# A change to a kernel

A Trainium2 kernel in Tile. Each change is traced through the code before it is run; then its result is given, and at the end why.

## The inputs

From the reference program:

~~~python
kernel_name = 'mk_conv_seq_d2_conv_nchw512_64207e'
def setup_inputs(seed: int = 0):
    np.random.seed(seed)
    _w = jnp.asarray
    def _rec_inputs():
        import jax
        import jax.numpy as jnp
        _gk = jax.random.key(seed)
        x = -0.0002928 + 1 * jax.random.normal(jax.random.fold_in(_gk, 1), (8, 512, 32, 32), jnp.float32)
        return x
    x = _rec_inputs()
    def _L0_conv_setup():
        import jax, jax.numpy as jnp
        import numpy as np
        GROUPS = 8
        N_HEADS = 8
        EPS = 1e-05
        key = jax.random.key(seed)
        ks = jax.random.split(key, 3)
        B, C, H, W = (8, 512, 32, 32)
        x = jax.random.normal(ks[0], (B, C, H, W), dtype=jnp.float32)
        qkv_w = jax.random.normal(ks[1], (3 * C, C), dtype=jnp.float32) * (1.0 / np.sqrt(C))
        proj_w = jax.random.normal(ks[2], (C, C), dtype=jnp.float32) * (1.0 / np.sqrt(C))
        return {'x': x, 'norm_gamma': jnp.ones((C,), jnp.float32), 'norm_beta': jnp.zeros((C,), jnp.float32), 'qkv_w': qkv_w, 'qkv_b': jnp.zeros((3 * C,), jnp.float32), 'proj_w': proj_w, 'proj_b': jnp.zeros((C,), jnp.float32)}
    _L0_conv_all = _L0_conv_setup()
    _L0_conv_in = {k: v for k, v in _L0_conv_all.items() if k in ('norm_gamma', 'norm_beta', 'qkv_w', 'qkv_b', 'proj_w', 'proj_b', )}
    del _L0_conv_all
    def _L1_conv_setup():
        import jax, jax.numpy as jnp
        import numpy as np
        EPS = 1e-05
        GROUPS = 8
        NUM_HEADS = 8
        def _group_norm(x, w, b):
            B, C, H, W = x.shape
            xg = x.reshape(B, GROUPS, -1)
            mean = xg.mean(axis=-1, keepdims=True)
            var = xg.var(axis=-1, keepdims=True)
            xn = ((xg - mean) * jax.lax.rsqrt(var + EPS)).reshape(B, C, H, W)
            return xn * w[None, :, None, None] + b[None, :, None, None]
        key = jax.random.key(seed)
        ks = jax.random.split(key, 6)
        C = 512
        s = 1.0 / np.sqrt(C)
        return {'x': jax.random.normal(ks[0], (8, C, 32, 32), dtype=jnp.float32), 'gn_w': jnp.ones((C,), jnp.float32), 'gn_b': jnp.zeros((C,), jnp.float32), 'wq': jax.random.normal(ks[1], (C, C), jnp.float32) * s, 'bq': jnp.zeros((C,), jnp.float32), 'wk': jax.random.normal(ks[2], (C, C), jnp.float32) * s, 'bk': jnp.zeros((C,), jnp.float32), 'wv': jax.random.normal(ks[3], (C, C), jnp.float32) * s, 'bv': jnp.zeros((C,), jnp.float32), 'wp': jax.random.normal(ks[4], (C, C), jnp.float32) * s, 'bp': jnp.zeros((C,), jnp.float32)}
    _L1_conv_all = _L1_conv_setup()
    _L1_conv_in = {k: v for k, v in _L1_conv_all.items() if k in ('gn_w', 'gn_b', 'wq', 'bq', 'wk', 'bk', 'wv', 'bv', 'wp', 'bp', )}
    del _L1_conv_all
    return {
        "x": x,
        "L0_conv_norm_gamma": _L0_conv_in["norm_gamma"],
        "L0_conv_norm_beta": _L0_conv_in["norm_beta"],
        "L0_conv_qkv_w": _L0_conv_in["qkv_w"],
        "L0_conv_qkv_b": _L0_conv_in["qkv_b"],
        "L0_conv_proj_w": _L0_conv_in["proj_w"],
        "L0_conv_proj_b": _L0_conv_in["proj_b"],
        "L1_conv_gn_w": _L1_conv_in["gn_w"],
        "L1_conv_gn_b": _L1_conv_in["gn_b"],
        "L1_conv_wq": _L1_conv_in["wq"],
        "L1_conv_bq": _L1_conv_in["bq"],
        "L1_conv_wk": _L1_conv_in["wk"],
        "L1_conv_bk": _L1_conv_in["bk"],
        "L1_conv_wv": _L1_conv_in["wv"],
        "L1_conv_bv": _L1_conv_in["bv"],
        "L1_conv_wp": _L1_conv_in["wp"],
        "L1_conv_bp": _L1_conv_in["bp"],
    }
~~~

## The kernel

This version passes the check below. Parts that the changes do not touch are left out, as marked.

~~~python
from collections import deque
from contextlib import ExitStack
import concourse.bass as bass
import concourse.tile as tile
from concourse import mybir
from concourse._compat import with_exitstack
from concourse.masks import make_identity
F32 = mybir.dt.float32
I32 = mybir.dt.int32
AF = mybir.ActivationFunctionType
ALU = mybir.AluOpType
AX = mybir.AxisListType
ET = mybir.EngineType
PSUM = bass.MemoryType.PSUM
DRAM = bass.MemoryType.DRAM
P = 128
B, C, H, W = 8, 512, 32, 32
S = H * W
NH = 8
HD = C // NH
GROUPS = 8
EPS = 1e-5
SCALE = HD ** -0.5
NC = C // P
NT = S // P
HALF = S // 2
HP = NH // 2
NVEC = 6 * NC
GAMMA, BETA, BQ, BK, BP, BV = (i * NC for i in range(6))
SUM_LIMIT = 1e10
LEAD = 2
RP = 32
NQ = P // RP
CH = C // 2
A11, S3, A12, A22, S1, S2, S4 = range(7)
NW = 7
K, V, Q, O = range(4)
FACTOR = {1: A11, 2: A12, 3: S4, 4: A22, 5: S1, 6: S2, 7: S3}
ORDER = (1, 5, 6, 2, 7, 3, 4)
OUTER = (1, 2, 6, 5, 7, 3, 4)
QT = HALF // 2
RING = 8
BLOCK = {1: (0, 0), 2: (0, 1), 4: (1, 1)}
class Env:
    def vec(self, layer, which, cc):
        at = layer * NVEC + which + cc
        return self.vec_sb[:, at : at + 1]
def make_constants(nc, const, env, vecs):
    env.vec_sb = const.tile([P, 2 * NVEC], F32, name="vec_sb")
    env.load_vecs = lambda: nc.sync.dma_start(env.vec_sb, vecs)
    gsize = C // GROUPS
    env.blk = const.tile([P, P], F32, name="blk")
    nc.gpsimd.memset(env.blk, 0.0)
    for g in range(P // gsize):
        sl = slice(g * gsize, (g + 1) * gsize)
        nc.gpsimd.memset(env.blk[sl, sl], 1.0 / gsize)
    env.neg_half = const.tile([P, NC], F32, name="neg_half")
    nc.gpsimd.memset(env.neg_half, -0.5)
# ... lines 59 to 62 left out
):
    nc = tc.nc
    xpool = ctx.enter_context(tc.tile_pool(name="xpool", bufs=2))
    acts = ctx.enter_context(tc.tile_pool(name="acts", bufs=1))
    epool = ctx.enter_context(tc.tile_pool(name="epool", bufs=LEAD + 3))
    apool = ctx.enter_context(tc.tile_pool(name="apool", bufs=2))
    small = ctx.enter_context(tc.tile_pool(name="small", bufs=2))
    dram = ctx.enter_context(tc.tile_pool(name="dram", bufs=2, space=DRAM))
    ring = ctx.enter_context(tc.tile_pool(name="ring", bufs=RING))
    wdram = ctx.enter_context(tc.tile_pool(name="wdram", bufs=1, space=DRAM))
    ps, turns = {}, [0]
    out_bias = acts.tile([P, 2, NC], F32, name="out_bias")
    out_step = acts.tile([P, 2, 2], F32, name="out_step")
    bias_step = acts.tile([P, 2, 2, 2], F32, name="bias_step")
    lmax = acts.tile([RP, 2, RP], F32, name="lmax")
    nc.gpsimd.memset(lmax, 1.0)
    rmax = acts.tile([RP, 2, RP], F32, name="rmax")
    nc.gpsimd.memset(rmax, 1.0)
    jobs = [(b0 + i, layer) for b0 in range(0, B, 2) for layer in range(2) for i in range(2)]
    xs = {}
    todo = []
    clock = [0.0]
    def later(delay, fn):
        todo.append((clock[0] + delay, fn))
    def advance(us):
        clock[0] += us
        due = [t for t in todo if t[0] <= clock[0]]
        for t in due:
            todo.remove(t)
            t[1]()
    def banks(half, use):
        if half in ps:
            ps.pop(half)[0].__exit__(None, None, None)
        turns[0] += 1
        guard = tc.tile_pool(
            name=f"ps{half}_{turns[0]}", bufs=2 if use == "two" else 1, space=PSUM,
            side=("left", "right")[half], reuse_waits="tile",
        )
        ps[half] = (guard, guard.__enter__())
    def two_banks(tag, name):
        return ps[0 if tag == "sc" else 1][1].tile([P, 2, HALF], F32, tag=tag, name=name)
    def bank(half, tag, name):
        return ps[half][1].tile([P, HALF], F32, tag=tag, name=name)
    def raw_block(layer, which, i, j):
        if which == O:
            w, at = wp[layer], 0
        else:
            w, at = wqkv[layer], {Q: 0, K: C, V: 2 * C}[which]
        cols = slice(at + i * CH, at + (i + 1) * CH)
        return w[j * CH : (j + 1) * CH, cols].rearrange("(cc p) o -> p cc o", p=P)
    factors, deep = {}, {}
    def load_blocks(w, layer, which):
        for i in range(2):
            for j in range(2):
                nc.sync.dma_start(w[:, 2 * j + i], raw_block(layer, which, i, j))
    def factor(w, part):
        if part == 0:
            nc.vector.tensor_add(w[:, S1], w[:, S3], w[:, A22])
        elif part == 1:
            nc.vector.tensor_sub(w[:, S2], w[:, S1], w[:, A11])
        elif part == 2:
            nc.vector.tensor_sub(w[:, S3], w[:, A11], w[:, S3])
        else:
            nc.vector.tensor_sub(w[:, S4], w[:, A12], w[:, S2])
    def store_factors(w, layer, which):
        keep = wdram.tile([P, NW, 2, CH], F32, name=f"keep_{which}_{layer}")
        nc.sync.dma_start(keep, w)
        factors[which, layer] = keep
    plan, held, raw = deque(), {}, set()
    def fetch():
        if not plan or len(held) == RING:
            return
        key = plan.popleft()
        n, which, o = key
        layer = jobs[n][1]
        w = ring.tile([P, NW, P], F32, tag="w", name=f"w_{which}_{n}_{o}")
        held[key] = w
        if which == V:
            nc.sync.dma_start(wide(w), factors[which, layer][:, FACTOR[o]])
        elif (which, layer, o) in deep:
            nc.sync.dma_start(w, deep[which, layer, o])
        else:
            if o in BLOCK:
                src = raw_block(layer, which, *BLOCK[o])
            else:
                src = factors[which, layer][:, FACTOR[o]]
            nc.sync.dma_start(wide(w), src)
            raw.add(key)
    def prepare(key):
        if key not in raw:
            return
        raw.discard(key)
        n, which, o = key
        w = held[key]
        for part in range(4):
            factor(w, part)
        keep = wdram.tile([P, NW, P], F32, name=f"deep_{which}_{jobs[n][1]}_{o}")
        deep[which, jobs[n][1], o] = keep
        later(1.0, lambda: nc.sync.dma_start(keep, w))
    def used(key):
        del held[key]
        later(2.5, fetch)
    def wide(w):
        return w.rearrange("p a b -> p (a b)")[:, : 2 * CH].rearrange("p (cc o) -> p cc o", cc=2)
    def x_tile(b):
        xs[b] = xpool.tile([P, NC, S], F32, tag="x", name=f"x_{b}")
        return xs[b]
    def load_x(b):
        for cc in range(NC):
            nc.sync.dma_start(xs[b][:, cc, :], x[b, cc * P : (cc + 1) * P, :])
    class Norm:
        def __init__(self, n):
            b, layer = jobs[n]
            self.n, self.b, self.layer = n, b, layer
            self.stats = small.tile([P, NC, 2, 6], F32, tag="stats", name=f"stats_{n}", bufs=1)
            self.mv = small.tile([P, NC, 2], F32, tag="mv", name=f"mv_{n}")
            self.mr = small.tile([P, NC, 2], F32, tag="mr", name=f"mr_{n}")
            self.mul = small.tile([P, NC], F32, tag="mul", name=f"mul_{n}", bufs=1)
        def stat(self, cc, sh):
            nc.vector.bn_stats(
                self.stats[:, cc, sh, :], xs[self.b][:, cc, sh * HALF : (sh + 1) * HALF]
            )
            if sh == 1:
                nc.vector.bn_aggr(
                    self.mv[:, cc, :], self.stats[:, cc, :, :].rearrange("p s k -> p (s k)")
                )
        def gather(self):
            self.dm = dram.tile([NC, P, 2], F32, tag="dm", name=f"dm_{self.n}")
            nc.sync.dma_start(self.dm.rearrange("c p k -> p c k"), self.mv)
            self.gm = small.tile([GROUPS, HD, 2], F32, tag="gm", name=f"gm_{self.n}", bufs=1)
            nc.sync.dma_start(self.gm, self.dm.rearrange("c (h p) k -> (c h) p k", h=2))
        def groups(self):
            n, gm = self.n, self.gm
            gs = small.tile([GROUPS, 6], F32, tag="gs", name=f"gs_{n}", bufs=1)
            ga = small.tile([GROUPS, 2], F32, tag="ga", name=f"ga_{n}", bufs=1)
            gv = small.tile([GROUPS, 1], F32, tag="gv", name=f"gv_{n}", bufs=1)
# ... lines 199 to 204 left out
            dg = dram.tile([GROUPS, 2], F32, tag="dg", name=f"dg_{n}")
# ... lines 206 to 211 left out
        def factors(self, chunks):
            g0 = self.layer * NVEC + GAMMA
            nc.vector.tensor_mul(
                self.mul[:, chunks], self.mr[:, chunks, 1], env.vec_sb[:, g0 : g0 + NC][:, chunks]
            )
        def scale(self, cc, cols=slice(0, S)):
            nc.vector.tensor_scalar(
                xn[0][:, cc, cols], xs[self.b][:, cc, cols], self.mr[:, cc, 0:1],
                self.mul[:, cc : cc + 1], ALU.subtract, ALU.mult,
            )
        def shift(self, cc, cols=slice(0, S)):
            nc.scalar.activation(
                xn[0][:, cc, cols], xn[0][:, cc, cols], AF.Identity,
                bias=env.vec(self.layer, BETA, cc),
            )
        def means_by_products(self, h, again):
            c = slice(2 * h, 2 * h + 2)
            dev = small.tile([P, 2], F32, tag="dev", name=f"dev_{h}", bufs=1)
            def mean():
                pm = bank(0, "v", f"pm_{h}")[:, :2]
                nc.tensor.matmul(pm, env.blk, self.mv[:, c, 0], start=True, stop=True)
                again()
                nc.vector.tensor_copy(self.mr[:, c, 0], pm)
                nc.vector.tensor_sub(dev, self.mv[:, c, 0], self.mr[:, c, 0])
                nc.vector.tensor_mul(dev, dev, dev)
                nc.vector.tensor_add(dev, dev, self.mv[:, c, 1])
            def var():
                pv = bank(1, "v", f"pvar_{h}")[:, :2]
                nc.tensor.matmul(pv, env.blk, dev, start=True, stop=True)
                nc.vector.tensor_scalar(dev, pv, EPS, None, ALU.add)
                nc.gpsimd.tensor_tensor(self.mr[:, c, 1], dev, env.neg_half[:, c], ALU.pow)
            return mean, var
    def norm_steps(n):
        norm = Norm(n)
        def scale(cc):
            if cc == 0:
                norm.factors(slice(0, NC))
                xn[0] = acts.tile([P, NC, S], F32, tag="xn", name=f"xn_{n}")
            norm.scale(cc)
# ... lines 251 to 253 left out
        steps = [norm.groups]
        for cc in range(NC + 1):
            def both(cc=cc):
                if cc > 0:
                    shift(cc - 1)
                if cc < NC:
                    scale(cc)
# ... lines 261 to 264 left out
    def combine(src, t, part):
        b11, b12 = src[:, 0:2, :HALF], src[:, 0:2, HALF:]
        b21, b22 = src[:, 2:4, :HALF], src[:, 2:4, HALF:]
        if part == 0:
            nc.vector.tensor_sub(t[:, 0], b12, b11)
        elif part == 1:
            nc.vector.tensor_sub(t[:, 1], b22, t[:, 0])
        elif part == 2:
            nc.vector.tensor_sub(b12, b22, b12)
        else:
            nc.vector.tensor_sub(t[:, 2], b21, t[:, 1])
    def right(src, t, o):
        if o in (4, 5, 6):
            return t[:, {5: 0, 6: 1, 4: 2}[o]]
        rows = 0 if o in (1, 7) else 2
        cols = slice(0, HALF) if o in (1, 2) else slice(HALF, S)
        return src[:, rows : rows + 2, cols]
    def inner_sums(part, direct):
        if direct:
            d = deep_x[0]
            r = xn[0].rearrange("p (j a) (t b e) -> p j a t b e", a=2, t=2, b=2)
            def blk(a, b):
                return r[:, :, a, :, b, :]
            def at(c):
                return d[:, c].rearrange("p (j t) e -> p j t e", j=2)
        else:
            d = deep_t[0]
            r = tx[0].rearrange("p k a (b e) -> p k a b e", b=2)
            def blk(a, b):
                return r[:, :, a, b, :]
            def at(c):
                return d[:, c]
        if part == 0:
            nc.vector.tensor_sub(at(0), blk(0, 1), blk(0, 0))
        elif part == 1:
            nc.vector.tensor_sub(at(1), blk(1, 1), at(0))
        elif part == 2:
            nc.vector.tensor_sub(at(2), blk(1, 1), blk(0, 1))
        else:
            nc.vector.tensor_sub(at(3), blk(1, 0), at(1))
    def chain(product, put5, put, z, y, u, w):
        def step(o):
            product(o, {1: z, 5: w, 6: z, 2: y, 7: z, 3: u, 4: z}[o], o in (1, 5))
            if o == 1:
                nc.scalar.copy(y, z)
            elif o == 5:
                put5(w)
            elif o == 6:
                nc.scalar.copy(u, z)
            elif o == 2:
                put(0, 0, y)
            elif o == 7:
                put(1, 1, z)
            elif o == 3:
                put(0, 1, u)
            else:
                put(1, 0, z)
        return step
    def half_phase(n, which, group, order):
        steps = []
        for i in range(2):
            z, y, u, w = (bank(i, b, f"{b}_{which}_{n}_{i}") for b in "zyuv")
            steps.append(chain(*group(i), z, y, u, w))
        thunks = []
        for o in order:
            key = (n, which, o)
            turns = (1, 0) if o == order[-1] and n > 0 else (0, 1)
            def first(o=o, i=turns[0]):
                steps[i](o)
                advance(1.72)
            def second(o=o, key=key, i=turns[1]):
                steps[i](o)
                if key in held:
                    used(key)
                advance(1.72)
            thunks += [first, second]
        return thunks
    def v_phase(n, order, first=None):
        vt[0] = acts.tile([P, NT, C], F32, tag="v", name=f"v_{n}")
        dst, src = vt[0], xn[0]
        def group(i):
            s5 = epool.tile([P, 2, HALF], F32, tag="e", name=f"s5_{n}_{i}")[:, 0, :]
            def product(o, ps, start):
                w = first[:, FACTOR[o]] if first is not None else wide(held[n, V, o])
                r = right(src, tx[0], o)
                for ti in range(2):
                    t0 = (2 * i + ti) * P
                    for cc in range(2):
                        nc.tensor.matmul(
                            ps[:, ti * CH : (ti + 1) * CH], r[:, cc, t0 : t0 + P], w[:, cc, :],
                            start=(start and ti == 0 and cc == 0), stop=(cc == 1),
                            skip_group_check=True,
                        )
            def tokens(ps):
                return ps.rearrange("p (t c) -> p t c", t=2)
            def put(oh, sh, ps):
                t0 = sh * NT // 2 + 2 * i
                to_ = dst[:, t0 : t0 + 2, oh * CH : (oh + 1) * CH]
                if sh == 0:
                    nc.scalar.copy(to_, tokens(ps))
                else:
                    nc.vector.tensor_add(to_, tokens(ps), tokens(s5))
            return product, lambda ps: nc.scalar.copy(s5, ps), put
        return half_phase(n, V, group, order)
    def sums_of_four(r, slots):
        def blk(a, b):
            return r[:, a, b * QT : (b + 1) * QT]
        def first():
            nc.vector.tensor_sub(slots[0], blk(0, 1), blk(0, 0))
            nc.vector.tensor_sub(slots[1], blk(1, 1), slots[0])
        def second():
            nc.vector.tensor_sub(slots[2], blk(1, 1), blk(0, 1))
            nc.vector.tensor_sub(slots[3], blk(1, 0), slots[1])
        return first, second
    class OutputSums:
        def __init__(self, n):
            self.n, self.src, self.at = n, qt[0], {}
        def steps(self, c):
            def first():
                n = self.n
                if c == 2:
                    t = to[0][:, 3].rearrange("p a (b e) -> p (a b) e", b=2)
                    slots = [t[:, i, :] for i in range(4)]
                elif c in (3, 4):
                    slots = []
                    for i in range(2):
                        t = apool.tile([P, HALF], F32, tag={3: "px", 4: "rb"}[c], name=f"os_{n}_{c}_{i}")
                        slots += [t[:, :QT], t[:, QT:]]
                else:
                    t = apool.tile([P, 2, HALF], F32, tag="acc", name=f"os_{n}_{c}")
                    t = t.rearrange("p a (b e) -> p (a b) e", b=2)
                    slots = [t[:, i, :] for i in range(4)]
                self.at[c] = slots
                self.pair = sums_of_four(right(self.src, to[0], OUTER[c]), slots)
                self.pair[0]()
            return [first, lambda: self.pair[1]()]
    def deep_phases(n, extra, outs=None):
        dst = {}
        chains = [(which, o) for which in ((O, K, Q) if outs else (K, Q)) for o in OUTER]
        tiles = {}
        def job(which):
            return n - 1 if which == O else n
        def begin(c):
            which, o = chains[c]
            m = job(which)
            b, layer = jobs[m]
            if o == OUTER[0] and which != O:
                name = "k" if which == K else "q"
                dst[which] = acts.tile([P, NC, S], F32, tag=name, name=f"{name}_{n}")
                (kt if which == K else qt)[0] = dst[which]
            if c + 2 < len(chains):
                ahead, oo = chains[c + 2]
                prepare((job(ahead), ahead, oo))
            if which == O and c in (3, 4):
                soon.extend(outs.steps(c + 2))
            e = epool.tile([P, 2, HALF], F32, tag="e", name=f"p_{n}_{c}")
            tiles[which, o] = e
            s5 = small.tile([P, QT], F32, tag="s5", name=f"s5_{n}_{c}", bufs=3)
# ... lines 423 to 426 left out
            if which == O:
                r = right(outs.src, to[0], o)
                sums = outs.at[c]
            else:
                r = right(xn[0], tx[0], o)
                if o in (4, 5, 6):
                    d = deep_t[0][:, :, {5: 0, 6: 1, 4: 2}[o], :]
                else:
                    d = deep_x[0][:, :, {1: 0, 7: 1, 2: 2, 3: 3}[o], :]
                sums = [d[:, i, :] for i in range(4)]
            moving = {
                1: r[:, 0, :QT], 2: r[:, 1, :QT], 3: r[:, 1, QT:],
                5: sums[0], 6: sums[1], 7: sums[2], 4: sums[3],
            }
            lhs = held[m, which, o]
            def bias(oo):
                if o in (1, 6, 7):
                    return None
                oc = oo if o == 2 else 2 + oo
                if which == O:
                    return (
                        out_step[:, layer, oo : oo + 1] if o == 3
                        else out_bias[:, layer, oc : oc + 1]
                    )
                if o == 3:
                    return bias_step[:, layer, int(which == Q), oo : oo + 1]
                return env.vec(layer, BK if which == K else BQ, oc)
            def product(i, ps, start):
                nc.tensor.matmul(
                    ps, lhs[:, FACTOR[i], :], moving[i], start=start, stop=True,
                    skip_group_check=True,
                )
            def put(oo, ph, ps):
                to_ = e[:, oo, ph * QT : (ph + 1) * QT]
                b = bias(oo)
                if ph == 0:
                    if b is None:
                        nc.scalar.copy(to_, ps)
                    else:
                        nc.scalar.activation(to_, ps, AF.Identity, bias=b)
                elif b is None:
                    nc.vector.tensor_add(to_, ps, s5)
                else:
                    nc.vector.scalar_tensor_tensor(to_, ps, b, s5, ALU.add, ALU.add)
            return chain(product, lambda ps: nc.scalar.copy(s5, ps), put, z, y, u, w)
        def end(c):
            which, o = chains[c]
            m = job(which)
            used((m, which, o))
            def p(k):
                return tiles[which, k]
            def add(to_, a, b):
                outer.append(lambda: nc.vector.tensor_add(to_, a, b))
            if which == O:
                b, layer = jobs[m]
                xt = xs[b]
                def more(oh, sh, *parts):
                    to_ = xt[:, 2 * oh : 2 * oh + 2, sh * HALF : (sh + 1) * HALF]
                    for part in parts:
                        add(to_, to_, p(part))
                def done(oh, sh):
                    if layer == 1:
                        rows = slice(oh * CH, (oh + 1) * CH)
                        cols = slice(sh * HALF, (sh + 1) * HALF)
                        last = outer.pop()
                        outer.append(lambda: (last(), nc.sync.dma_start(
                            out[b, rows, cols].rearrange("(c p) s -> p c s", p=P),
                            xt[:, 2 * oh : 2 * oh + 2, cols],
                        )))
# ... lines 496 to 518 left out
            def quarter(oh, sh):
                return d[:, 2 * oh : 2 * oh + 2, sh * HALF : (sh + 1) * HALF]
# ... lines 521 to 533 left out
        live = {}
        soon, outer = deque(), deque()
        def thunk(c, j):
            def go():
                if j == 0:
                    live[c] = begin(c)
                live[c](ORDER[j])
                if ORDER[j] in (7, 3):
                    if soon:
                        soon.popleft()()
                    if outer:
                        outer.popleft()()
                    elif extra and extra[0][0] <= c:
                        extra.popleft()[1]()
                if j == 6:
                    end(c)
                    if c + 1 == len(chains):
                        while outer:
                            outer.popleft()()
                advance(0.43)
            return go
        for which, o in chains[:2]:
            prepare((job(which), which, o))
        at = sorted((7 * c + 2 * j, c, j) for c in range(len(chains)) for j in range(7))
        return [thunk(c, j) for _, c, j in at]
    def plain_weights(n):
        layer = jobs[n][1]
        w = acts.tile([P, NC, C], F32, tag="deep", name="w_last")
        nc.sync.dma_start(w, wp[layer].rearrange("(cc p) o -> p cc o", p=P))
        return w
    def plain_proj(n, w):
        b, layer = jobs[n]
        xt = xs[b]
        for sh in range(2):
            cols = slice(sh * HALF, (sh + 1) * HALF)
            for oc in range(NC):
# ... lines 570 to 578 left out
                )
                nc.sync.dma_start(out[b, oc * P : (oc + 1) * P, cols], xt[:, oc, cols])
                advance(3.5)
    class Attention:
        def __init__(self, n):
            self.n, self.q, self.k, self.v = n, qt[0], kt[0], vt[0]
            if n + 1 == len(jobs):
                self.groups = [(hp, sh) for sh in range(2) for hp in range(HP)]
            else:
                self.groups = [(hp, sh) for hp in range(HP) for sh in range(2)]
            self.steps = [(g, kc) for g in range(len(self.groups)) for kc in range(NT)]
            self.es, self.acc, self.po = {}, {}, {}
        def scores(self, i):
            n, q, k = self.n, self.q, self.k
            groups, steps, es = self.groups, self.steps, self.es
            g, kc = steps[i]
            hp, sh = groups[g]
            sc = two_banks("sc", f"sc_{n}_{i}")
            for h in range(2):
                for j in range(2):
                    r = slice(j * HD, (j + 1) * HD)
                    k0 = kc * P + h * HD
                    nc.tensor.matmul(
                        sc[h * HD : (h + 1) * HD, j, :], k[r, hp, k0 : k0 + HD],
                        q[r, hp, sh * HALF : (sh + 1) * HALF], start=True, stop=True,
                    )
            e = epool.tile([P, 2, HALF], F32, tag="e", name=f"e_{n}_{i}")
# ... lines 606 to 609 left out
        def add(self, i):
            g, kc = self.steps[i]
            acc, e = self.acc, self.es[i]
            if kc == 1:
                acc[g] = apool.tile([P, 2, HALF], F32, tag="acc", name=f"acc_{self.n}_{g}")
                nc.vector.tensor_add(acc[g], self.es[i - 1], e)
            elif kc > 1:
                nc.vector.tensor_add(acc[g], acc[g], e)
        def values(self, i):
            n, v = self.n, self.v
            groups, steps, es, po = self.groups, self.steps, self.es, self.po
            g, kc = steps[i]
            hp, sh = groups[g]
            if kc == 0:
                po[g] = two_banks("po", f"po_{n}_{g}")
            e = es.pop(i)
            for h in range(2):
                r = slice(h * HD, (h + 1) * HD)
                for j in range(2):
                    d0 = (2 * hp + j) * HD
                    nc.tensor.matmul(
                        po[g][j * HD : (j + 1) * HD, h, :], v[r, kc, d0 : d0 + HD], e[r, j, :],
                        start=(kc == 0), stop=(kc == NT - 1),
                    )
        def finish(self, g):
            n, q, m = self.n, self.q, g % 2
            hp, sh = self.groups[g]
            to_ = q[:, hp, sh * HALF : (sh + 1) * HALF]
            if m == 0:
                self.r = small.tile([P, 2, RP], F32, tag="r", name=f"r_{n}_{g}", bufs=1)
                self.place = []
            nc.vector.tensor_reduce(
                self.r[:, m, :], self.acc.pop(g).rearrange("p j (b e) -> p (j b) e", e=RP), AX.X,
                ALU.add, apply_transpose=True,
            )
            p = self.po.pop(g)
            px = apool.tile([P, HALF], F32, tag="px", name=f"px_{n}_{g}")
            nc.scalar.copy(px, p[:, 0, :])
            nc.vector.tensor_add(to_, p[:, 1, :], px)
            self.place.append(to_)
            if m == 0:
                return
            lr = small.tile([RP, NQ, 2, RP], F32, tag="lr", name=f"lr_{n}_{g}", bufs=1)
            for i in range(NQ):
                nc.sync.dma_start(lr[:, i], self.r[i * RP : (i + 1) * RP])
            rd = dram.tile([2, 2, HALF], F32, tag="rd", name=f"rd_{n}_{g}")
            place, rb = self.place, []
            def invert():
                lt = small.tile([RP, 2, RP], F32, tag="lt", name=f"lt_{n}_{g}", bufs=1)
                ri = small.tile([RP, 2, RP], F32, tag="ri", name=f"ri_{n}_{g}", bufs=1)
                rt = small.tile([RP, 2, RP], F32, tag="rt", name=f"rt_{n}_{g}", bufs=1)
                nc.vector.tensor_reduce(lt, lr.rearrange("p a g b -> p g b a"), AX.X, ALU.add)
                nc.vector.reciprocal(ri, lt)
                for i in range(2):
                    nc.vector.transpose(rt[:, i, :], ri[:, i, :])
                nc.sync.dma_start(rd.rearrange("m j (b e) -> (j b) m e", e=RP), rt)
                nc.vector.tensor_max(lmax, lmax, lt)
                nc.vector.tensor_max(rmax, rmax, ri)
                for i in range(2):
                    rb.append(apool.tile([P, HALF], F32, tag="rb", name=f"rb_{n}_{g}_{i}"))
                    for j in range(2):
                        nc.sync.dma_start(
                            rb[i][j * HD : (j + 1) * HD, :],
                            rd[i, j : j + 1, :].to_broadcast([HD, HALF]),
                        )
            def normalise(i):
                nc.vector.tensor_mul(place[i], place[i], rb[i])
            ends = g + 1 == len(self.groups)
            later(6.0 if ends else 7.6, invert)
            later(11.5 if ends else 14.6, lambda: normalise(0))
            later(12.2 if ends else 16.4, lambda: normalise(1))
        def run(self, chores):
            steps = self.steps
            self.add(1)
            for i in range(2, len(steps) + LEAD):
                if i < len(steps):
                    self.scores(i)
                self.values(i - LEAD)
                g, kc = steps[i - LEAD]
                if kc == NT - 1:
                    self.finish(g)
                    advance(0.85)
                if i in chores:
                    chores[i]()
                advance(1.71)
    def judge():
        nc.vector.tensor_max(lmax, lmax, rmax)
        nc.vector.tensor_max(lmax[:, 0, :], lmax[:, 0, :], lmax[:, 1, :])
        worst = small.tile([RP, RP], F32, tag="worst", name="worst", bufs=1)
        nc.vector.tensor_copy(worst, lmax[:, 0, :])
        nc.vector.tensor_reduce(worst[:, 0:1], lmax[:, 0, :], AX.X, ALU.max)
        turned = small.tile([RP, RP], F32, tag="turned", name="turned", bufs=1)
        nc.vector.transpose(turned, worst)
        top = small.tile([1, 1], F32, tag="top", name="top")
        nc.vector.tensor_reduce(top, turned[0:1, :], AX.X, ALU.max)
        nc.vector.tensor_scalar(env.sound, top, SUM_LIMIT, None, ALU.is_le)
    def sums(n):
        def start():
            tx[0] = acts.tile([P, 3, 2, HALF], F32, tag="t", name=f"t_{n}")
            combine(xn[0], tx[0], 0)
        return [start] + [lambda part=part: combine(xn[0], tx[0], part) for part in (1, 2, 3)]
    def out_sums(n, outs):
        def start():
            to[0] = acts.tile([P, 4, 2, HALF], F32, tag="k", name=f"to_{n}")
            combine(outs.src, to[0], 0)
        def part(i):
            return lambda: combine(outs.src, to[0], i)
        steps = outs.steps(0) + [start] + outs.steps(1) + [part(1)] + outs.steps(2)
        steps += outs.steps(3) + [part(2)] + outs.steps(4) + [part(3)]
        for i, step in enumerate(steps):
            later((10.4 if i < 2 else 11.6) + 0.8 * i, step)
    def deep_steps(n):
        def sums_(part, direct):
            if part == 0 and direct:
                d = acts.tile([P, 4, 7, QT], F32, tag="deep", name=f"deep_{n}")
                deep_x[0], deep_t[0] = d[:, :, :4, :], d[:, :, 4:, :]
            inner_sums(part, direct)
        return [
            lambda part=part, direct=direct: sums_(part, direct)
            for direct in (True, False) for part in range(4)
        ]
    def extend_plan(n):
        plan.extend((n, V, o) for o in ORDER)
        plan.extend((n - 1, O, o) for o in ORDER)
        plan.extend((n, which, o) for which in (K, Q) for o in OUTER)
    def make_out_bias(layer, delay):
        rows = [
            epool.tile([P, 2, HALF], F32, tag="e", name=f"rows_{layer}_{i}") for i in range(2)
        ]
        bvb = apool.tile([P, C], F32, tag="px", name=f"bvb_{layer}")
        for i in range(2):
            nc.sync.dma_start(
                rows[i], wrows[layer][i * CH : (i + 1) * CH].rearrange("(oc p) c -> p oc c", p=P)
            )
        nc.sync.dma_start(bvb, bv[layer : layer + 1, :].to_broadcast([P, C]))
        def part(oc):
            r = rows[oc // 2][:, oc % 2, :]
            nc.vector.tensor_mul(r, r, bvb)
            nc.vector.tensor_reduce(out_bias[:, layer, oc : oc + 1], r, AX.X, ALU.add)
            if oc == NC - 1:
                a0 = layer * NVEC + BP
                nc.vector.tensor_add(
                    out_bias[:, layer, :], out_bias[:, layer, :], env.vec_sb[:, a0 : a0 + NC]
                )
                nc.vector.tensor_sub(
                    out_step[:, layer, :], out_bias[:, layer, 0:2], out_bias[:, layer, 2:4]
                )
        for oc in range(NC):
            later(delay + 1.4 * oc, lambda oc=oc: part(oc))
    def first_factors(put, which_layers):
        box = []
        def start():
            box.append(acts.tile([P, 2, NW, 2, CH], F32, tag="deep", name=f"raw_{len(factors)}"))
            for i, (which, layer) in enumerate(which_layers):
                load_blocks(box[0][:, i], layer, which)
        put(3, start)
        at = 14
        for i, (which, layer) in enumerate(which_layers):
            for part in range(4):
                at += 4
                put(at, lambda i=i, part=part: factor(box[0][:, i], part))
            put(at + 1, lambda i=i, which=which, layer=layer: store_factors(
                box[0][:, i], layer, which
            ))
# ... lines 774 to 776 left out
    def idle_products(half, tag, name, cols=HALF):
        nc.tensor.matmul(
            bank(half, tag, name)[:, :cols], env.blk,
            env.blk.unsqueeze(1).to_broadcast([P, HALF // P, P])[:, : cols // P],
            start=True, stop=True,
        )
    for half in range(2):
# ... lines 784 to 786 left out
    def load_chunk(cc):
        for sh in range(2):
            cols = slice(sh * HALF, (sh + 1) * HALF)
            nc.sync.dma_start(xs[0][:, cc, cols], x[0, cc * P : (cc + 1) * P, cols])
    def load_block(w, which, i, j):
        nc.sync.dma_start(w[:, 2 * j + i], raw_block(0, which, i, j))
    v0 = acts.tile([P, NW, 2, CH], F32, tag="q", name="raw_v0")
    k0 = acts.tile([P, NW, 2, CH], F32, tag="k", name="raw_k0")
# ... lines 795 to 808 left out
    xn[0] = acts.tile([P, NC, S], F32, tag="xn", name="xn_0")
# ... lines 810 to 812 left out
    def normed(chunks, cols):
        for cc in chunks:
            norm.scale(cc, cols)
            norm.shift(cc, cols)
    for sh in range(2):
        norm.stat(0, sh)
    for sh in range(2):
        norm.stat(1, sh)
    mean, var = norm.means_by_products(0, lambda: idle_products(0, "y", "again_a"))
    mean()
    var()
    for i in range(3):
        idle_products(i % 2, "y", f"again_b{i}")
    for sh in range(2):
# ... lines 827 to 831 left out
    for sh in range(2):
        norm.stat(3, sh)
    first[0]()
    mean, var = norm.means_by_products(1, lambda: None)
    mean()
    t[0]()
# ... lines 838 to 852 left out
    for part in range(4):
        factor(k0, part)
    store_factors(k0, 0, K)
    for layer in range(2):
        for i, which in enumerate((BK, BQ)):
            a0 = layer * NVEC + which
            nc.gpsimd.tensor_sub(
# ... lines 860 to 862 left out
    def first_plan():
        plan.extend((0, which, o) for which in (K, Q) for o in OUTER)
        for _ in range(RING):
            fetch()
    for i, step in enumerate(deep_steps(0)):
        later(0.2 + 1.7 * i if i < 4 else 5.2 + 1.7 * i, step)
    later(5.0, first_plan)
    later(21.0, lambda: store_factors(v0, 0, V))
    for thunk in first[6:-1]:
        thunk()
    advance(0.0)
    rest = first[-1:]
    extra = deque((0, lambda part=part: factor(q0, part)) for part in range(4))
    extra.append((1, lambda: store_factors(q0, 0, Q)))
    reads, steps = norm_steps(1)
    for n in range(-1, len(jobs)):
        last = n + 1 == len(jobs)
        outs = None
        if n >= 0:
            chores = {}
            def put(i, fn):
                while i in chores:
                    i += 1
                chores[i] = fn
            if last:
                w = plain_weights(n)
            else:
                if n == 0:
                    first_factors(put, [(O, 0), (V, 1)])
                elif n == 1:
                    first_factors(put, [(K, 1), (Q, 1)])
                elif n == 2:
                    first_factors(put, [(O, 1)])
                for i, fn in enumerate(reads if n == 0 else [fn for _, fn in extra]):
                    put(2 + i, fn)
                for i, fn in zip((18, 26, 28, 30, 32, 34, 37, 40, 42, 44), steps + sums(n + 1)):
                    put(i, fn)
                if n > 2:
                    for i, fn in enumerate(deep_steps(n + 1)):
                        put(46 + 2 * i, fn)
                put(61, lambda: (extend_plan(n + 1), [fetch() for _ in range(RING)]))
            assert max(chores, default=0) < NT * len(att.groups)
            att.run(chores)
            banks(0, "one")
            banks(1, "one")
            if last:
                advance(100.0)
                advance(100.0)
                judge()
                plain_proj(n, w)
                break
            outs = OutputSums(n)
            out_sums(n, outs)
            if n in (0, 2):
                later(0.5, lambda layer=jobs[n][1]: make_out_bias(layer, 3.5))
            if n <= 2:
                for i, step in enumerate(deep_steps(n + 1)):
                    later((1.0 if i < 3 else 20.0) + 1.5 * i, step)
            first = v_phase(n + 1, ORDER)
            for thunk in first[:-1]:
                thunk()
            rest = first[-1:]
            extra = deque()
            if jobs[n][1] == 1 and jobs[n][0] + 2 < B:
                extra.append((8, lambda b=jobs[n][0] + 2: (x_tile(b), load_x(b))))
            if n + 2 < len(jobs):
                reads, steps = norm_steps(n + 2)
                extra.extend((14, fn) for fn in reads)
        both = deep_phases(n + 1, extra, outs)
        both[0]()
        rest[0]()
        if n < 0:
            later(12.0, lambda: load_x(1))
        for thunk in both[1:-3]:
            thunk()
# ... lines 938 to 950 left out
):
    nc = tc.nc
    QB = 256
    QPB = QB // P
    const = ctx.enter_context(tc.tile_pool(name="gconst", bufs=1))
    xpool = ctx.enter_context(tc.tile_pool(name="gx", bufs=1))
    acts = ctx.enter_context(tc.tile_pool(name="gacts", bufs=1))
    ppool = ctx.enter_context(tc.tile_pool(name="gp", bufs=4))
    ptpool = ctx.enter_context(tc.tile_pool(name="gpt", bufs=2))
    small = ctx.enter_context(tc.tile_pool(name="gsmall", bufs=2))
    ps_sc = ctx.enter_context(tc.tile_pool(name="gps_sc", bufs=2, space=PSUM))
    ps_tp = ctx.enter_context(tc.tile_pool(name="gps_tp", bufs=2, space=PSUM))
    ps_acc = ctx.enter_context(tc.tile_pool(name="gps_acc", bufs=2, space=PSUM))
    ident = const.tile([P, P], F32, name="ident")
    make_identity(nc, ident)
    wqkv_sb = [const.tile([P, NC, 3 * C], F32, name=f"wqkv_sb{i}") for i in range(2)]
    wp_sb = [const.tile([P, NC, C], F32, name=f"wp_sb{i}") for i in range(2)]
    bv_sb = [const.tile([P, C], F32, name=f"bv_gb{i}") for i in range(2)]
    for i in range(2):
        nc.sync.dma_start(wqkv_sb[i], wqkv[i].rearrange("(cc p) o -> p cc o", p=P))
        nc.sync.dma_start(wp_sb[i], wp[i].rearrange("(cc p) o -> p cc o", p=P))
        nc.sync.dma_start(bv_sb[i], bv[i : i + 1, :].to_broadcast([P, C]))
    def group_norm(layer, xt):
        stats = small.tile([P, NC, 2, 6], F32, tag="stats", name=f"gstats{layer}")
        mv = small.tile([P, NC, 2], F32, tag="mv", name=f"gmv{layer}")
# ... lines 976 to 979 left out
        pm = ps_acc.tile([P, 512], F32, tag="acc", name=f"gpm{layer}")
        nc.tensor.matmul(pm[:, :NC], env.blk, mv[:, :, 0], start=True, stop=True)
        mean = small.tile([P, NC], F32, tag="mean", name=f"gmean{layer}")
        nc.vector.tensor_copy(mean, pm[:, :NC])
        dev = small.tile([P, NC], F32, tag="dev", name=f"gdev{layer}")
# ... lines 985 to 987 left out
        pv = ps_acc.tile([P, 512], F32, tag="acc", name=f"gpvar{layer}")
        nc.tensor.matmul(pv[:, :NC], env.blk, dev, start=True, stop=True)
        var = small.tile([P, NC], F32, tag="var", name=f"gvar{layer}")
        nc.vector.tensor_scalar(var, pv[:, :NC], EPS, None, ALU.add)
        nc.gpsimd.tensor_tensor(var, var, env.neg_half, ALU.pow)
        mul = small.tile([P, NC], F32, tag="mul", name=f"gmul{layer}")
        g0 = layer * NVEC + GAMMA
        nc.vector.tensor_mul(mul, var, env.vec_sb[:, g0 : g0 + NC])
        xn = acts.tile([P, NC, S], F32, tag="xn", name=f"gxn{layer}")
# ... lines 997 to 1005 left out
    def projections(layer, xn):
        w = wqkv_sb[layer]
        q = acts.tile([P, NC, S], F32, tag="q", name=f"gq{layer}")
        k = acts.tile([P, NC, S], F32, tag="k", name=f"gk{layer}")
        v = acts.tile([P, NT, C], F32, tag="v", name=f"gv{layer}")
        for oc in range(NC):
            for which, dst, bias in ((0, q, BQ), (1, k, BK)):
                for sh in range(2):
                    cols = slice(sh * HALF, (sh + 1) * HALF)
                    o0 = which * C + oc * P
                    ps = ps_acc.tile([P, 512], F32, tag="acc", name=f"gpqk{layer}_{oc}_{which}_{sh}")
# ... lines 1017 to 1029 left out
        for t in range(NT):
            ps = ps_acc.tile([P, 512], F32, tag="acc", name=f"gpv{layer}_{t}")
# ... lines 1032 to 1038 left out
    def attention(layer, q, k, v):
        for hp in range(HP):
            for qb in range(S // QB):
                tag = f"{layer}_{hp}_{qb}"
                pT = [
                    ptpool.tile([P, NT, QB], F32, tag="pT", name=f"gpT{tag}_{j}") for j in range(2)
                ]
                for ql in range(QPB):
                    q0 = qb * QB + ql * P
                    for j in range(2):
                        rows = slice(j * HD, (j + 1) * HD)
                        sc = ps_sc.tile([P, S], F32, tag="sc", name=f"gsc{tag}_{ql}_{j}")
# ... lines 1051 to 1056 left out
                        nmax = small.tile([P, 1], F32, tag="nmax", name=f"gnmax{tag}_{ql}_{j}")
                        rsum = small.tile([P, 1], F32, tag="rsum", name=f"grsum{tag}_{ql}_{j}")
                        nc.vector.tensor_reduce(nmax, sc, AX.X, ALU.max, negate=True)
                        e = ppool.tile([P, S], F32, tag="e", name=f"ge{tag}_{ql}_{j}")
# ... lines 1061 to 1063 left out
                        for half in range(2):
                            tp = ps_tp.tile([P, 4, P], F32, tag="tp", name=f"gtp{tag}_{ql}_{j}_{half}")
# ... lines 1066 to 1071 left out
                po = ps_acc.tile([P, 512], F32, tag="acc", name=f"gpo{tag}")
# ... lines 1073 to 1080 left out
    def project_out(layer, o, xt):
        for oc in range(NC):
            for sh in range(2):
                cols = slice(sh * HALF, (sh + 1) * HALF)
                ps = ps_acc.tile([P, 512], F32, tag="acc", name=f"gpp{layer}_{oc}_{sh}")
# ... lines 1086 to 1093 left out
    with tc.For_i(0, B, 1) as b:
        xt = xpool.tile([P, NC, S], F32, tag="x", name="gxt")
        nc.sync.dma_start(xt, x[bass.ds(b, 1)].rearrange("o (cc p) s -> p (o cc) s", p=P))
        for layer in range(2):
# ... lines 1098 to 1113 left out
):
    nc = tc.nc
    env = Env()
    const = ctx.enter_context(tc.tile_pool(name="const", bufs=1))
    env.sound = const.tile([1, 1], I32, name="sound")
# ... lines 1119 to 1124 left out
def kernel(**inputs):
# ... lines 1126 to 1130 left out
    def cols(v):
        return v.reshape(-1, P).T
# ... lines 1133 to 1156 left out
    d = {
        name: nc.dram_tensor(name, v.shape, mybir.dt.from_np(v.dtype), kind="ExternalInput").ap()
        for name, v in arrays.items()
    }
    out = nc.dram_tensor("out_dram", (B, C, S), F32, kind="ExternalOutput").ap()
# ... lines 1162 to 1170 left out
~~~

## The check

Each version is built for the chip and then run in the instruction-level simulator with its race detector on. The run must end, and the outputs must be finite and agree with the reference within bounds. A version can fail by a data race, a semaphore race, a deadlock, NaN or inf, wrong values, a read of memory that it has not written, or a refusal by the build. The simulator fills memory that was never written with NaN and refuses most reads of bytes that still belong to an earlier tile. Tile gives a tile its slot at its first write; tiles of one tag take their slots in the order in which the code first writes them, while other ready work may be reordered; a deadlock over slots is found when the kernel is built. The race detector takes semaphore waits and drains, with what follows from them, as order. Queue order serves between TensorE's matmuls and transposes, except in the row-tile case below; on another engine it does not order a compute instruction's write after an earlier compute instruction's read, whatever the distance. It also counts as data races, when nothing orders them, two engines on one PSUM bank and 32-partition quadrant, reads included; two matmuls from different row tiles of one tiling mode into one bank and quadrant; and two Pool instructions in which different Q7 cores both read or both write the same 16 partitions, the cores being counted from each operand's start partition. A wait on an engine's compute instruction covers its earlier compute instructions. Most reads of SBUF or PSUM bytes last written under another tensor's name are refused, padding included.

## Change 1, to the kernel above

~~~diff
--- before.py
+++ after.py
@@ -86,7 +86,7 @@
         todo.append((clock[0] + delay, fn))
     def advance(us):
         clock[0] += us
-        due = [t for t in todo if t[0] <= clock[0]]
+        due = sorted((t for t in todo if t[0] <= clock[0]), key=lambda t: t[0])
         for t in due:
             todo.remove(t)
             t[1]()
@@ -385,13 +385,16 @@
                 if c == 2:
                     t = to[0][:, 3].rearrange("p a (b e) -> p (a b) e", b=2)
                     slots = [t[:, i, :] for i in range(4)]
-                elif c in (3, 4):
+                elif c == 3:
                     slots = []
                     for i in range(2):
-                        t = apool.tile([P, HALF], F32, tag={3: "px", 4: "rb"}[c], name=f"os_{n}_{c}_{i}")
+                        t = apool.tile([P, HALF], F32, tag="px", name=f"os_{n}_{c}_{i}")
                         slots += [t[:, :QT], t[:, QT:]]
                 else:
-                    t = apool.tile([P, 2, HALF], F32, tag="acc", name=f"os_{n}_{c}")
+                    if c == 4:
+                        t = apool.tile([P, 2, HALF], F32, tag="rb", name=f"os_{n}_{c}", bufs=1)
+                    else:
+                        t = apool.tile([P, 2, HALF], F32, tag="acc", name=f"os_{n}_{c}")
                     t = t.rearrange("p a (b e) -> p (a b) e", b=2)
                     slots = [t[:, i, :] for i in range(4)]
                 self.at[c] = slots
@@ -637,7 +640,6 @@
             to_ = q[:, hp, sh * HALF : (sh + 1) * HALF]
             if m == 0:
                 self.r = small.tile([P, 2, RP], F32, tag="r", name=f"r_{n}_{g}", bufs=1)
-                self.place = []
             nc.vector.tensor_reduce(
                 self.r[:, m, :], self.acc.pop(g).rearrange("p j (b e) -> p (j b) e", e=RP), AX.X,
                 ALU.add, apply_transpose=True,
@@ -646,14 +648,18 @@
             px = apool.tile([P, HALF], F32, tag="px", name=f"px_{n}_{g}")
             nc.scalar.copy(px, p[:, 0, :])
             nc.vector.tensor_add(to_, p[:, 1, :], px)
-            self.place.append(to_)
             if m == 0:
                 return
+            before = self.groups[g - 1]
+            if before[0] == hp:
+                place = q[:, hp, :].rearrange("p (m e) -> p m e", m=2)
+            else:
+                place = q[:, hp - 1 : hp + 1, sh * HALF : (sh + 1) * HALF]
             lr = small.tile([RP, NQ, 2, RP], F32, tag="lr", name=f"lr_{n}_{g}", bufs=1)
             for i in range(NQ):
                 nc.sync.dma_start(lr[:, i], self.r[i * RP : (i + 1) * RP])
             rd = dram.tile([2, 2, HALF], F32, tag="rd", name=f"rd_{n}_{g}")
-            place, rb = self.place, []
+            rb = []
             def invert():
                 lt = small.tile([RP, 2, RP], F32, tag="lt", name=f"lt_{n}_{g}", bufs=1)
                 ri = small.tile([RP, 2, RP], F32, tag="ri", name=f"ri_{n}_{g}", bufs=1)
@@ -665,19 +671,17 @@
                 nc.sync.dma_start(rd.rearrange("m j (b e) -> (j b) m e", e=RP), rt)
                 nc.vector.tensor_max(lmax, lmax, lt)
                 nc.vector.tensor_max(rmax, rmax, ri)
-                for i in range(2):
-                    rb.append(apool.tile([P, HALF], F32, tag="rb", name=f"rb_{n}_{g}_{i}"))
-                    for j in range(2):
-                        nc.sync.dma_start(
-                            rb[i][j * HD : (j + 1) * HD, :],
-                            rd[i, j : j + 1, :].to_broadcast([HD, HALF]),
-                        )
-            def normalise(i):
-                nc.vector.tensor_mul(place[i], place[i], rb[i])
+                rb.append(apool.tile([P, 2, HALF], F32, tag="rb", name=f"rb_{n}_{g}", bufs=1))
+                for j in range(2):
+                    nc.sync.dma_start(
+                        rb[0][j * HD : (j + 1) * HD],
+                        rd[:, j, :].unsqueeze(0).to_broadcast([HD, 2, HALF]),
+                    )
+            def normalise():
+                nc.vector.tensor_mul(place, place, rb[0])
             ends = g + 1 == len(self.groups)
-            later(6.0 if ends else 7.6, invert)
-            later(11.5 if ends else 14.6, lambda: normalise(0))
-            later(12.2 if ends else 16.4, lambda: normalise(1))
+            later(9.9 if ends else 7.6, invert)
+            later(16.4 if ends else 16.2, normalise)
         def run(self, chores):
             steps = self.steps
             self.add(1)
@@ -714,13 +718,17 @@
             combine(outs.src, to[0], 0)
         def part(i):
             return lambda: combine(outs.src, to[0], i)
-        steps = outs.steps(0) + [start] + outs.steps(1) + [part(1)] + outs.steps(2)
-        steps += outs.steps(3) + [part(2)] + outs.steps(4) + [part(3)]
-        for i, step in enumerate(steps):
-            later((10.4 if i < 2 else 11.6) + 0.8 * i, step)
+        steps = outs.steps(0) + [start] + outs.steps(3) + outs.steps(1) + [part(1)]
+        steps += outs.steps(2) + [part(2)] + outs.steps(4) + [part(3)]
+        early = 9.0 if n in (0, 2) else 3.2
+        times = (0.3, 1.1, 1.9, early, early + 0.8, 15.2, 16.0, 16.8, 18.0, 18.8, 19.6, 20.8, 21.6, 22.4)
+        for at, step in zip(times, steps):
+            later(at, step)
     def deep_steps(n):
+        made = []
         def sums_(part, direct):
-            if part == 0 and direct:
+            if not made:
+                made.append(True)
                 d = acts.tile([P, 4, 7, QT], F32, tag="deep", name=f"deep_{n}")
                 deep_x[0], deep_t[0] = d[:, :, :4, :], d[:, :, 4:, :]
             inner_sums(part, direct)
@@ -895,11 +903,13 @@
                     first_factors(put, [(O, 1)])
                 for i, fn in enumerate(reads if n == 0 else [fn for _, fn in extra]):
                     put(2 + i, fn)
-                for i, fn in zip((18, 26, 28, 30, 32, 34, 37, 40, 42, 44), steps + sums(n + 1)):
+                for i, fn in zip((18, 26, 28, 30, 32, 34, 37, 40, 43, 46), steps + sums(n + 1)):
                     put(i, fn)
+                deep_first = deep_steps(n + 1)
                 if n > 2:
-                    for i, fn in enumerate(deep_steps(n + 1)):
-                        put(46 + 2 * i, fn)
+                    for i, fn in enumerate(deep_first[4:]):
+                        put(50 + 3 * i, fn)
+                    del deep_first[4:]
                 put(61, lambda: (extend_plan(n + 1), [fetch() for _ in range(RING)]))
             assert max(chores, default=0) < NT * len(att.groups)
             att.run(chores)
@@ -914,10 +924,9 @@
             outs = OutputSums(n)
             out_sums(n, outs)
             if n in (0, 2):
-                later(0.5, lambda layer=jobs[n][1]: make_out_bias(layer, 3.5))
-            if n <= 2:
-                for i, step in enumerate(deep_steps(n + 1)):
-                    later((1.0 if i < 3 else 20.0) + 1.5 * i, step)
+                later(0.3, lambda layer=jobs[n][1]: make_out_bias(layer, 3.2))
+            for at, step in zip((4.8, 6.0, 8.9, 10.1, 30.0, 31.5, 33.0, 34.5), deep_first):
+                later(at, step)
             first = v_phase(n + 1, ORDER)
             for thunk in first[:-1]:
                 thunk()
~~~

### Trace

1. The diff, hunk by hunk.
 - `advance`: due items are sorted by time.
 - `OutputSums.first`: c == 3 keeps two `px` tiles; c == 4 takes one [P, 2, HALF] tile of tag `rb`, bufs=1.
 - `finish`: `self.place` goes; `place` becomes one view of q.
 - `invert`/`normalise`: one `rb` tile, two broadcast DMAs, one multiply, new delays.
 - `out_sums`: new step order, explicit times.
 - `deep_steps`: whichever step runs first allocates `deep`.
 - Main loop: chores 43 and 46; for n > 2 the `deep_t` steps at 50, 53, 56, 59; the other deep steps go on the clock after attention; `make_out_bias` at 0.3 with delay 3.2.

2. Sorting. `sorted(..., key=lambda t: t[0])` never compares functions and is stable on ties. `todo.remove(t)` still finds its tuple. Items added while the list runs are not in `due`; they fire at a later advance. A `later(1.0, ... dma_start(keep, w))` still precedes the far later fetch of that key. Closed.

3. `place`. For an ordinary job `groups` holds (hp, 0), (hp, 1); at odd g, `before[0] == hp`, so place is q[:, hp, :] as [P, 2, 512] with m = sh. For the last job the pairs are (hp-1, sh), (hp, sh), with hp odd; place is q[:, hp-1:hp+1, cols], also [P, 2, 512], and m = 0 is hp-1. `self.r[:, m, :]` uses m = g % 2, so the row of rd matches in both orders.

4. The broadcast. `rd[:, j, :]` is [2, 512]; `unsqueeze(0).to_broadcast([HD, 2, HALF])` is [64, 2, 512], and `rb[0][j * HD : (j + 1) * HD]` has the same shape. Both j halves are written, so all 128 partitions exist before the multiply. The destination names each element once; the Trainium skill says that a DMA source may repeat. The multiply is three SBUF operands from partition 0, all in one quadrant start, legal on VectorE.

5. Slots of `rb`: 1 x 4 KiB where there were 2 x 2 KiB, so no growth. Could a second tile be written before the first is read? `invert` comes 7.6 after finish and `normalise` 16.2; the next odd finish is 16 steps later, about 16 * 1.71 + 2 * 0.85 = 29. So each multiply precedes the next write of `rb`. All uses give bufs=1.

6. Does any output sum read q before its last normalise? Let T be the clock when attention returns. The last `finish` is followed by 0.85 and 1.71, so T = finish + 2.56; invert is due at T+7.34 and normalise at T+13.84. Its place is q[:, 3, :], rows 2:4, that is b21 and b22. Before T+15.2 the steps are steps(0) (OUTER 1: b11), `start` (b12 - b11), and steps(3) (OUTER 5: t[:, 0]). They touch rows 0:2 only. Groups 4 and 5 normalised hp 2, about T-15; hp 0 and 1 earlier. steps(1) reads b21 at 15.2. V thunks advance by 1.72, giving 13.76 and 15.48, so normalise and steps(1) both fire at 15.48; the sort puts 13.84 first.

7. The remaining order. There are 2+1+2+2+1+2+1+2+1 = 14 steps and 14 times. part(1) writes t[:, 1] at 16.8 before steps(2) reads it at 18.0; part(2) rewrites b12 at 19.6 after every b12 reader and before steps(4) (OUTER 7) at 20.8. Thirteen V thunks reach 22.36, so `outs.at[0]` to `outs.at[4]` are set before `both[0]`; part(3) at 22.4 fires in that thunk's own advance, long before OUTER 4, whose steps are queued at c == 4. The c == 2 slots use to[:, 3], allocated by `start`.

8. Tag `px`, two slots, for n = 0 and 2. `make_out_bias`, due at 0.3, fires at clock T+1.72. Its parts are then due at 1.72 + 3.2 + 1.4 * oc = 4.92, 6.32, 7.72, 9.12. steps(3) is due at 9.0 and 9.8. All three of 9.0, 9.12 and 9.8 fire at the 10.32 advance. Does steps(3) ask for two slots while `bvb` still has a reader ahead? `first` calls tile() twice, but pair[0] writes slots[0] and slots[1], both in the first tile. The second tile is first written by pair[1] at 9.8. Sorted, the order is: first tile written, part(3) reads `bvb` for the last time, second tile written. With a slot given at the first write, the first tile takes the free slot and the second takes the one `bvb` leaves. No cycle; the margin is one step. For other n, steps(3) at 3.2 meets no `bvb`, and attention's `px` tiles were read at finish.

9. Tags `acc`, `k` and `e`. os_0 at 0.3 and os_1 at 15.2 take the two `acc` slots after finish popped the attention's sums; c = 5 and 6 follow as chains 0 and 1 go by. `to` takes `k` at 1.9, after all scores were issued in program order, so a wait on k's readers suffices. The two `rows` tiles and two `s5` tiles fit five `e` slots, and the rows' last read, at 9.12, waits for nothing behind it.

10. Tag `deep`, bufs 1, 4 * 7 * 256 floats as before. For n > 2 sums end at chore 46, so tx is complete when `deep_t` is filled at 50 to 59; `made` allocates at 50, after the deep phases of job n finished reading. The four direct steps fill slots 0:4 of the same tile at T+4.8 to T+10.1 from xn, which nobody rewrites there. For n <= 2 all eight are on the clock from 4.8, after the raw factor tiles: for n = 0 the second store lands at chore 47 and sums part 3 slides to 48, all inside attention. The last non-direct step is at T+34.5. Chain 7, the first K chain, begins after 46 deep thunks plus the V ones, near T+44, so every sum is written before its matmul.

11. Other paths. For n = -1, `deep_steps(0)` still runs its steps in order, allocating in the first. On the last job `deep_first` is not read, since the loop breaks; `advance(100.0)` runs invert (9.9) then normalise (16.4) before `judge` and `plain_proj`, and the sort keeps that order. Chores stay below 64: 59 and 61. The unprinted parts of `begin`, `end` and `scores` are not altered by the diff.

12. Weighing. No access was found that is unordered, unwritten or misplaced. The riskiest point is `px` for n = 0 and 2, a possible slot deadlock; it is closed by `sums_of_four`, whose `first` writes only slots[0] and slots[1], with part(3) sorted between the two steps. Next is the early reading of q, closed by rows 0:2. The forecast is a pass.

Verdict before the run: it passes the check (chance of passing: 84 in 100).

### Result

The version passed the check.

## Why change 1 passed

A near version deadlocked:

~~~text
DeadlockException: Deadlock detected!
Tile x_2_5495 (needed by I-5496, InstDMACopy from kernel.py::172) is waiting for a slot of tag 'x' of pool 'xpool' (bufs=2); all of that tag's slots are held by x_0_111, x_1_114.
Tile raw_5_2463 (needed by I-2464, InstDMACopy from kernel.py::117) is waiting for a slot of tag 'deep' of pool 'acts' (bufs=1); all of that tag's slots are held by deep_1_1748.
Tile os_0_3_1_1790 (needed by I-1793, InstTensorTensor from kernel.py::376) is waiting for a slot of tag 'px' of pool 'apool' (bufs=2); all of that tag's slots are held by bvb_0_1732, os_0_3_0_1789.
[cut]
~~~

From that version to this one:

~~~diff
--- before.py
+++ after.py
@@ -87,5 +87,5 @@
     def advance(us):
         clock[0] += us
-        due = [t for t in todo if t[0] <= clock[0]]
+        due = sorted((t for t in todo if t[0] <= clock[0]), key=lambda t: t[0])
         for t in due:
             todo.remove(t)
~~~

The narrow point is tag `px` of `apool`, two slots. After attention 0, `make_out_bias` fires at T+1.72 and writes `bvb`, whose last reader, `part(3)`, is due at 1.72 + 3.2 + 4.2 = T+9.12. The two steps of `outs.steps(3)` are due at T+9.0 and T+9.8. V thunks advance by 1.72, so all three come due in the same advance, at T+10.32.

`out_sums` queued its steps before `part(3)` was queued. In list order both `px` tiles would be written first, the second needing the slot that `bvb` holds for a read issued later on the same engine. The near version's message shows this: `os_0_3_1_1790`, wanted by a tensor_tensor, waits while `bvb_0_1732` and `os_0_3_0_1789` hold the slots. The `x` and `deep` waits are likely consequences.

`sorted(..., key=lambda t: t[0])`, the only line that differs, issues 9.0, 9.12, 9.8. `first` writes only the first tile, through slots[0] and slots[1]; `part(3)` then reads `bvb` for the last time; `second` writes the other tile.

The rule, a slot taken at the first write and first writes of one tag in code order, is Tile's; the message agrees with it, since the tile that waits is wanted by the instruction that writes it. The build found that deadlock, so no program reached a chip. The pass settles nothing about the chip.

The trace in hindsight. The forecast was right. Step 8 decided it: it put the 9.0, 9.12 and 9.8 items in one advance at 10.32, saw that the second `px` tile is first written by `pair[1]`, and took the sort as what lets `bvb` go in between. The near version's deadlock names exactly those tiles. Recounted: 6 * 1.72 = 10.32, 1.72 + 3.2 + 3 * 1.4 = 9.12, and in step 10, 46 thunks before chain 7. The pass settles the open doubts of steps 5, 6 and 9 for the simulator. Step 11 rests on `begin`, `end` and `scores` being unaltered by the diff.

To carry over. When delayed work is re-timed, list the items that come due in one advance and the order in which they are issued; for each tag with few slots, check that the last reader of a held tile is issued before the write that needs its slot.
